# A change to a kernel

A Trainium2 kernel in raw Bass. Each change is traced through the code before it is run; then its result is given, and at the end why.

## The inputs

From the reference program:

~~~python
kernel_name = 'mk_early_fusion_d1_tok_img1024_r4_9099bf'
~~~

The reference program's inputs, by name, type and shape:

~~~text
x: float32 [16, 64, 256, 4]
txt: float32 [16, 32, 256]
L0_tok_Wq_w: float32 [64, 64]
L0_tok_Wq_b: float32 [64]
L0_tok_Wk_w: float32 [64, 64]
L0_tok_Wk_b: float32 [64]
L0_tok_Wv_w: float32 [64, 64]
L0_tok_Wv_b: float32 [64]
L0_tok_w_bias: float32 [256, 256]
L0_tok_out_w: float32 [256, 256]
L0_tok_out_b: float32 [256]
L0_tok_ln_g: float32 [256]
L0_tok_ln_b: float32 [256]
L0_tok_local_mask: bool [256, 256]
L0_attn_Wq: float32 [256, 256]
L0_attn_bq: float32 [256]
L0_attn_Wk: float32 [256, 256]
L0_attn_bk: float32 [256]
L0_attn_Wv: float32 [256, 256]
L0_attn_bv: float32 [256]
L0_attn_Wo: float32 [256, 256]
L0_attn_bo: float32 [256]
L0_ffn_W_exp: float32 [256, 1024]
L0_ffn_b_exp: float32 [1024]
L0_ffn_up_weights: float32 [10, 512, 2, 2]
L0_ffn_up_bias: float32 [1024]
L0_ffn_down_weights: float32 [10, 512, 2, 2]
L0_ffn_W_con: float32 [1024, 256]
L0_ffn_b_con: float32 [256]
L0_ffn_down_bias: float32 [256]
~~~

## The kernel

This version passes the check below. Parts that the changes do not touch are left out, as marked.

~~~python
from contextlib import ExitStack
import concourse.bass as bass
import numpy as np
from concourse import mybir
ALU = mybir.AluOpType
ACT = mybir.ActivationFunctionType
F32 = mybir.dt.float32
F32R = mybir.dt.float32r
BF16 = mybir.dt.bfloat16
U8 = mybir.dt.uint8
U32 = mybir.dt.uint32
AX_X = mybir.AxisListType.X
P = 128
BATCH, C, L, H = 16, 64, 256, 4
LT = 32
S = L + LT
D = C * H
NH, HD = 16, 16
HID = 1024
STAGES = 10
TILES = BATCH * L // P + BATCH * LT // P
IMG_TILES = BATCH * L // P
EPS = 1e-5
MASKED = -1e30
KEEP = 3e38
SLOTS_Q = (0, 0, 0, 1, 1, 2)
SLOTS_K = (0, 1, 2, 0, 1, 0)
SR = HD * len(SLOTS_Q)
NPARTS = 3
M_COLS = 2 * NH + 4
# ... lines 31 to 36 stand in the diff
FF_STEPS = TILES * P // FF_TOK
IN_BLOCK = 7
PATHS = 8 * (2 * P - 2)
def stage_columns(stage, inputs_free):
    n = 2 ** (IN_BLOCK - stage) if inputs_free else 2 ** (stage + 1)
    return 8 * (n - 2), n
class Batch:
    def __init__(self, n, half, parity):
        self.n, self.half, self.parity = n, half, parity
        self.fixed = isinstance(n, int)
class Turn:
    def __init__(self, loop, start, count=BATCH):
        self.loop, self.start, self.count = loop, start, count
    def is_step(self, n):
        return self.loop is None and self.start == n
    def batch(self, lag):
        c = self.start - lag
        if self.loop is None:
            return Batch(c, c // 2, c % 2) if 0 <= c < self.count else None
        return Batch(self.loop * 2 + c, self.loop + c // 2, c % 2)
def run_steps(eng, step, peel, count, lags, first=0):
    for i in range(first, peel):
        step(Turn(None, i, count))
    with eng.Fori(0, (count - peel) // 2) as loop:
        for u in range(2):
            step(Turn(loop, peel + u, count))
    for i in range(count, count + lags):
        step(Turn(None, i, count))
def wait_since(eng, sem, value):
    if isinstance(value, int) and value <= 0:
        return
    eng.wait_ge(sem, value)
def apart(eng, passed):
    eng.sem_inc(passed, 1)
def split_product(pe, out, a, b, start=True, stop=True, check=False):
    pe.matmul(out, a[0], b[0], start=start, stop=False, skip_group_check=check)
    pe.matmul(out, a[0], b[1], start=False, stop=False, skip_group_check=check)
    return pe.matmul(out, a[1], b[0], start=False, stop=stop, skip_group_check=check)
def build(nc, io):
    ctx = ExitStack()
    with ctx:
        def sb(name, shape, dt=F32, where=ctx):
            return where.enter_context(nc.sbuf_tensor(name, shape, dt))
        def sem(name):
            return ctx.enter_context(nc.semaphore(name))
        class K:
            pass
        k = K()
        k.io = io
        k.sem, k.sb = sem, sb
        k.psum = ctx.enter_context(nc.psum_tensor("psum", [P, 8, 512], F32))
        k.passed_sp, k.passed_dve, k.passed_pool = sem("passed_sp"), sem("passed_dve"), sem("passed_pool")
        k.h_all = sb("h_all", [P, TILES, D])
        k.h_ready = sem("h_ready")
        k.h_done = sem("h_done")
        k.stat_txt = sb("stat_txt", [LT, BATCH, 2])
        k.ident = sb("ident", [P, P])
        k.ident_bf = sb("ident_bf", [P, P], BF16)
        k.mask_q = sb("mask_q", [P, 512], BF16)
        k.mask_txt = sb("mask_txt", [P, LT], BF16)
        k.keep_txt = sb("keep_txt", [P, LT])
        k.half_neg = sb("half_neg", [P, 64])
        k.rows = sb("rows", [P, 7, D])
        k.w_att = [sb(f"w_att_{x}", [P, 4, 2, D], F32R) for x in ("hi", "lo")]
        k.b_qk = sb("b_qk", [P, 2, 2])
        with ExitStack() as early:
            k.table = {x: sb(f"table_{x}", [P, HID * D // P], F32, early) for x in ("up", "dn")}
            k.fold_dn = [sb(f"fold_dn_{i}", [P, 8, D], F32, early) for i in range(2)]
        k.w_up = [sb(f"w_up_{x}", [P, 2, 8, P], F32R) for x in ("hi", "lo")]
        k.w_dn = [sb(f"w_dn_{x}", [P, 8, D], F32R) for x in ("hi", "lo")]
        k.b_gelu = sb("b_gelu", [P, 8])
        k.parts_dram = nc.dram_tensor("parts_dram", (2, 2, NPARTS, HD, 8, 2 * S), BF16, kind="Internal").ap()
        k.mrow_dram = nc.dram_tensor("mrow_dram", (2, NPARTS, M_COLS, P), BF16, kind="Internal").ap()
# ... lines 110 to 116 stand in the diff
            k.w_out = [sb(f"w_out_{x}", [P, 2, D], F32R, mixing) for x in ("hi", "lo")]
            mixing_phase = mix_tokens(nc, k, mixing)
            preparing = prepare(nc, k, mixing)
        with ExitStack() as own:
            feeding = feed_forward(nc, k, own)
        with ExitStack() as own:
            attending = attend(nc, k, own)
            run_phases(nc, preparing, mixing_phase, attending, feeding)
def run_phases(nc, *phases):
    with nc.Block() as block:
        @block.sync
        def _(sp):
            for phase in phases:
                phase["sync"](sp)
        @block.scalar
        def _(act):
            for phase in phases:
                phase["scalar"](act)
        @block.vector
        def _(dve):
            for phase in phases:
                phase["vector"](dve)
        @block.tensor
        def _(pe):
            for phase in phases:
                phase["tensor"](pe)
        @block.gpsimd
        def _(pool):
            for phase in phases:
                phase["gpsimd"](pool)
def prepare(nc, k, own):
    sb, sem, io = lambda n, s, d=F32: k.sb(n, s, d, own), k.sem, k.io
    cols = {"up": UP_COLS, "dn": D}
    fold = {"up": [sb(f"fold_up_{i}", [P, 8, UP_COLS]) for i in range(2)], "dn": k.fold_dn}
    table = {x: k.table[x][:, 0:PATHS] for x in cols}
    cross = sb("cross", [P, N_CROSS, UP_COLS])
# ... lines 153 to 158 stand in the diff
    raw_mask = sb("raw_mask", [P, 2, L // 4], U32)
    masked_ew = sb("masked_ew", [P, 2, L])
    raw_bq = sb("raw_bq", [P, 1])
    raw_bqk = sb("raw_bqk", [P, 2, 2])
    up_bias = sb("up_bias", [P, 8])
    txt = sb("txt", [P, 4, D])
    txt_stats = sb("txt_stats", [P, 4, 6])
    txt_mv = sb("txt_mv", [P, 4, 2])
    txt_ve = sb("txt_ve", [P, 4])
    k.txt_rn = sb("txt_rn", [P, 4, 2])
    k.zeroed = sem("raw_zeroed")
    coef_in = sem("coef_in")
    fold_in = {x: sem(f"fold_in_{x}") for x in cols}
    table_in = {x: sem(f"table_in_{x}") for x in cols}
    path_steps = {x: sem(f"path_steps_{x}") for x in cols}
    block_ps = {x: sem(f"block_ps_{x}") for x in cols}
    crossed = sem("crossed")
    folded = sem("folded")
    tok_in, att_in, out_in, ew_in, small_in, txt_in = (
        sem(x) for x in ("tok_in", "att_in", "out_in", "ew_in", "small_in", "txt_in"))
    split_hi, k.split_lo = sem("split_hi"), sem("split_lo")
    mask_steps, tri_copied = sem("mask_steps"), sem("tri_copied")
    ew_masked, small_done = sem("ew_masked"), sem("small_done")
    stats_txt, k.rn_txt, k.stat_moved = sem("stats_txt"), sem("rn_txt"), sem("stat_moved")
    up_turned, up_hi, k.up_lo, dn_hi, k.dn_lo = (
# ... lines 184 to 201 stand in the diff
        sp.dma_start(txt[:], io["txt"].rearrange("(t p) d -> p t d", p=P)).then_inc(txt_in, 16)
# ... lines 203 to 220 stand in the diff
            if n == 5:
                k.mix_first["x_hi"](act)
            if x == "dn" and i == 0:
                act.wait_ge(fold_in[x], 16)
            for f in range(8):
                if i:
                    act.wait_ge(folded, 8 * order[x, i - 1] + (f ^ bit) + 1)
                elif x == "up":
                    act.wait_ge(block_ps["up"], (f ^ bit) + 1)
                wait_since(act, folded, 8 * n + f + 1 - N_CROSS)
                act.activation(cross[:, f % N_CROSS, 0:cols[x]], unit(x, i, f ^ bit), ACT.Copy,
                               scale=coef[x][:, s - IN_BLOCK, f, 1:2]).then_inc(crossed, 1)
        act.wait_ge(ew_masked, 1)
        act.activation(k.ew[:], masked_ew[:], ACT.Exp).then_inc(act_done, 1)
        act.wait_ge(block_ps["dn"], 8)
        act.activation(k.w_dn[0][:].rearrange("p f c -> p (f c)"), k.psum[:, 0:4].rearrange("p b c -> p (b c)"),
                       ACT.Copy).then_inc(dn_hi, 1)
        for a in range(2):
            act.wait_ge(up_turned, a + 1)
            act.activation(k.w_up[0][:, a].rearrange("p c q -> p (c q)"),
                           k.psum[:, 4 + 2 * a:6 + 2 * a].rearrange("p b c -> p (b c)"), ACT.Copy).then_inc(up_hi, 1)
    def vector(dve):
        def multiply_paths(x):
            free_in = x == "dn"
            stages = list(range(IN_BLOCK))[::-1] if free_in else list(range(IN_BLOCK))
            dve.wait_ge(table_in[x], 16)
            at, n = stage_columns(stages[0], free_in)
            for i, s in enumerate(stages[1:]):
                to, m = stage_columns(s, free_in)
                if i:
                    dve.wait_ge(path_steps[x], i)
                before = table[x][:, at:at + 8 * n].rearrange("p (f n) -> p f n", f=8)
                if free_in:
                    before, split = before.unsqueeze(3).broadcast_to([P, 8, n, 2]), "p (f n b) -> p f n b"
                else:
                    before, split = before.unsqueeze(2).broadcast_to([P, 8, 2, n]), "p (f b n) -> p f b n"
                dve.tensor_tensor(table[x][:, to:to + 8 * m].rearrange(split, f=8, b=2), before,
                                  table[x][:, to:to + 8 * m].rearrange(split, f=8, b=2), ALU.mult).then_inc(path_steps[x], 1)
                at, n = to, m
        dve.memset(raw_tok[:], 0.0).then_inc(k.zeroed, 1)
# ... lines 261 to 269 stand in the diff
            if n == 4:
                multiply_paths("dn")
            if n == 5:
                dve.wait_ge(txt_in, 16)
                for t in range(4):
                    dve.bn_stats(txt_stats[:, t], txt[:, t]).then_inc(stats_txt, 1)
                dve.wait_ge(stats_txt, 4)
                for t in range(4):
                    dve.bn_aggr(txt_mv[:, t], txt_stats[:, t]).then_inc(stats_txt, 1)
            for f in range(8):
                dve.wait_ge(crossed, 8 * n + (f | 1 if (x, i) == ("up", 0) else f) + 1)
                if i:
                    dve.wait_ge(folded, 8 * order[x, i - 1] + f + 1)
                elif x == "up":
                    dve.wait_ge(block_ps["up"], f + 1)
                dve.scalar_tensor_tensor(
                    out=fold[x][(i + 1) % 2][:, f, :], in0=unit(x, i, f), scalar=coef[x][:, s - IN_BLOCK, f, 0:1],
                    in1=cross[:, f % N_CROSS, 0:cols[x]], op0=ALU.mult, op1=ALU.add).then_inc(folded, 1)
        dve.wait_ge(small_in, 48)
        dve.wait_ge(folded, 8 * (order["up", LAST] + 1))
        dve.tensor_tensor(k.b_gelu[:], fold["up"][(LAST + 1) % 2][:, :, D], up_bias[:], ALU.add).then_inc(k.dn_lo, 1)
        dve.wait_ge(dn_hi, 1)
        dve.tensor_tensor(k.w_dn[1][:].rearrange("p f c -> p (f c)"), k.psum[:, 0:4].rearrange("p b c -> p (b c)"),
                          k.w_dn[0][:].bitcast(F32).rearrange("p f c -> p (f c)"), ALU.subtract).then_inc(k.dn_lo, 1)
        for a in range(2):
            dve.wait_ge(up_hi, a + 1)
            flat = lambda w: w[:, a].rearrange("p c q -> p (c q)")
            dve.tensor_tensor(flat(k.w_up[1]), k.psum[:, 4 + 2 * a:6 + 2 * a].rearrange("p b c -> p (b c)"),
                              flat(k.w_up[0]).bitcast(F32), ALU.subtract).then_inc(k.up_lo, 1)
    def tensor(pe):
        def through_block(x, f):
            at, n = stage_columns(IN_BLOCK - 1 if x == "up" else 0, x == "dn")
            out = k.psum[:, f, 0:UP_COLS] if x == "up" else k.psum[:, f // 2, D * (f % 2):D * (f % 2) + D]
            pe.matmul(out, table[x][:, at + n * f:at + n * (f + 1)], fold[x][0 if x == "up" else (LAST + 1) % 2][:, f, :],
                      start=True, stop=True).then_inc(block_ps[x], 1)
        pe.wait_ge(path_steps["up"], IN_BLOCK - 1)
        pe.wait_ge(fold_in["up"], 16)
        for f in range(8):
            through_block("up", f)
        pe.wait_ge(path_steps["dn"], IN_BLOCK - 1)
        pe.wait_ge(folded, 8 * (order["dn", LAST] + 1))
        for f in range(8):
            through_block("dn", f)
        pe.wait_ge(folded, 8 * (order["up", LAST] + 1))
        pe.wait_ge(mask_steps, 2)
        for a in range(2):
            for f in range(8):
                last = pe.transpose(k.psum[:, 4 + 2 * a + f // 4, P * (f % 4):P * (f % 4) + P],
                                    fold["up"][(LAST + 1) % 2][:, f, P * a:P * a + P], k.ident[:])
            last.then_inc(up_turned, 1)
    def gpsimd(pool):
        pool.memset(k.ident[:], 1.0).then_inc(mask_steps, 1)
        pool.wait_ge(mask_steps, 1)
        pool.affine_select(out=k.ident[:], in_=k.ident[:], compare_op=ALU.is_equal, fill=0.0, base=0,
                           pattern=[[-1, P]], channel_multiplier=1).then_inc(mask_steps, 1)
        pool.memset(k.mask_q[:], 0.0)
        pool.memset(k.keep_txt[:], KEEP).then_inc(mask_steps, 1)
        pool.wait_ge(mask_steps, 3)
        pool.tensor_scalar(k.ident_bf[:], k.ident[:], 1.0, 0.0, ALU.mult, ALU.add).then_inc(mask_steps, 1)
        pool.affine_select(out=k.mask_q[:].rearrange("p (r k) -> p r k", r=4),
                           in_=k.mask_q[:].rearrange("p (r k) -> p r k", r=4), compare_op=ALU.is_ge,
                           fill=MASKED, base=0, pattern=[[0, 4], [-1, P]], channel_multiplier=1).then_inc(mask_steps, 1)
        for j in range(4):
            pool.wait_ge(mask_steps, 5 + j)
            pool.affine_select(out=k.keep_txt[LT * j:LT * j + LT], in_=k.keep_txt[LT * j:LT * j + LT],
                               compare_op=ALU.is_ge, fill=0.0, base=0, pattern=[[1, LT]],
                               channel_multiplier=-1).then_inc(mask_steps, 1)
        pool.wait_ge(mask_steps, 9)
        pool.memset(k.mask_txt[:], 0.0).then_inc(tri_copied, 1)
        for j in range(4):
            pool.wait_ge(tri_copied, 1 + j)
# ... lines 341 to 355 stand in the diff
        k.mix_first["x_lo"](pool)
        pool.wait_ge(stats_txt, 8)
        pool.wait_ge(k.zeroed, 3)
        pool.tensor_scalar(txt_ve[:], txt_mv[:, :, 1], 1.0, EPS, ALU.mult, ALU.add).then_inc(small_done, 1)
        pool.tensor_scalar(k.txt_rn[:, :, 1], txt_mv[:, :, 0], -1.0, 0.0, ALU.mult, ALU.add).then_inc(small_done, 1)
        pool.wait_ge(small_done, 2)
        pool.tensor_tensor(k.txt_rn[:, :, 0], txt_ve[:], k.half_neg[:, 0:4], ALU.pow).then_inc(k.rn_txt, 1)
        pool.wait_ge(k.rn_txt, 1)
        pool.tensor_tensor(k.txt_rn[:, :, 1], k.txt_rn[:, :, 1], k.txt_rn[:, :, 0], ALU.mult).then_inc(k.rn_txt, 1)
        pool.wait_ge(small_in, 48)
        pool.tensor_scalar(k.b_qk[:, 0], raw_bqk[:, 0], HD ** -0.5, 0.0, ALU.mult, ALU.add)
        pool.tensor_scalar(k.b_qk[:, 1], raw_bqk[:, 1], 1.0, 0.0, ALU.mult, ALU.add).then_inc(small_done, 1)
        pool.tensor_tensor(k.rows[:, 5], k.rows[:, 5], k.rows[:, 6], ALU.add).then_inc(small_done, 1)
        pool.wait_ge(att_in, 64)
        for w in range(4):
            split(k.w_att[0][:, w], k.w_att[1][:, w], raw_att[:, w], 4 + w)
    return {"sync": sync, "scalar": scalar, "vector": vector, "tensor": tensor, "gpsimd": gpsimd}
OUT_B, LN_G, LN_B, ATT_BV, ATT_BO, FF_B = range(6)
def mix_tokens(nc, k, own):
    sb, sem, io = lambda n, s, d=F32: k.sb(n, s, d, own), k.sem, k.io
    x_raw = sb("x_raw", [P, 2, 2, L])
    x_hi = sb("x_hi", [P, 2, 2, L], F32R)
    x_lo = sb("x_lo", [P, 2, 2, L], F32R)
    xt_raw = sb("xt_raw", [P, 2, 2, D])
    xtb = sb("xtb", [P, 2, D])
    ek = sb("ek", [P, 2, 2, D])
    ekv = sb("ekv", [P, 2, 2, D])
    eq = sb("eq", [P, 512])
    den = sb("den", [P, 512])
    rec = sb("rec", [P, 512])
    y = sb("y", [P, 2, L])
    y_hi = sb("y_hi", [P, 2, L], F32R)
    y_lo = sb("y_lo", [P, 2, L], F32R)
    h1 = sb("h1", [P, 2, D])
    st1 = sb("st1", [P, 2, 6])
    mv1 = sb("mv1", [P, 2, 2])
    ve1 = sb("ve1", [P, 2])
    rn1 = sb("rn1", [P, 2, 2])
    z = sb("z", [P, 2, D])
    zg = sb("zg", [P, 2, D])
    x_loaded = [sem(f"x_loaded{i}") for i in range(2)]
    xt_loaded = [sem(f"xt_loaded{i}") for i in range(2)]
    names = ("x_hi_ready x_lo_ready q_ps kv_ps ek_ready nd_ps den_ready rec_ready "
             "y_hi_ready y_lo_ready out_ps xtb_ready st1_ready mv1_ready ve1_ready rstd1_ready rn1_ready "
             "z_ready zg_ready").split()
    s = {n: sem("mix_" + n) for n in names}
    k.ekv_ready, k.eq_ready, k.y_ready, k.h1_ready = (sem("mix_" + n) for n in ("ekv_ready", "eq_ready", "y_ready", "h1_ready"))
    QB, KVB, OUTB = 0, 1, 5
    NUMB, DENB = (3, 6), (4, 7)
    bank = lambda i: k.psum[:, i]
    def row(i):
        return k.rows[:, i].unsqueeze(1).broadcast_to([P, 2, D])
    def round_x(act, b):
        act.wait_ge(x_loaded[b.parity], (b.half + 1) * 16)
        wait_since(act, s["q_ps"], b.n - 1)
        act.activation(x_hi[:, b.parity], x_raw[:, b.parity], ACT.Copy).then_inc(s["x_hi_ready"], 1)
    def rest_x(pool, b):
        pool.wait_ge(s["x_hi_ready"], b.n + 1)
        wait_since(pool, s["q_ps"], b.n - 1)
        pool.tensor_tensor(x_lo[:, b.parity], x_raw[:, b.parity], x_hi[:, b.parity].bitcast(F32),
                           ALU.subtract).then_inc(s["x_lo_ready"], 1)
    def starts(b):
        return b and b.fixed and b.n == 0
    first = Batch(0, 0, 0)
    k.mix_first = {"x_hi": lambda act: round_x(act, first), "x_lo": lambda pool: rest_x(pool, first)}
    def sync(sp):
        def step(turn):
            if b := turn.batch(0):
                wait_since(sp, s["x_lo_ready"], b.n - 1)
                apart(sp, k.passed_sp)
                sp.dma_start(x_raw[:, b.parity].rearrange("p a l -> p (a l)"), io["x"][b.n] if b.fixed else
                             io["x"][bass.ds(b.n, 1)].rearrange("o p c -> (o p) c")).then_inc(x_loaded[b.parity], 16)
            if b := turn.batch(3):
                wait_since(sp, s["xtb_ready"], b.n - 1)
                apart(sp, k.passed_sp)
                src = io["xt"][bass.ds(b.n, 1)].rearrange("o (t p) d -> p (o t) d", p=P)
                sp.dma_start(xt_raw[:, b.parity], src).then_inc(xt_loaded[b.parity], 16)
        run_steps(sp, step, 6, BATCH, 3)
    def scalar(act):
        act.wait_ge(k.split_lo, 3)
        def step(turn):
# ... lines 437 to 448 left out
            if b := turn.batch(1):
                act.wait_ge(s["kv_ps"], b.n + 1)
                wait_since(act, s["nd_ps"], b.n - 1)
                act.activation(ek[:, b.parity].rearrange("p t (a c) -> p t a c", a=2),
                               k.psum[:, KVB:KVB + 2].rearrange("p t (a v c) -> p t a v c", a=2, v=2)[:, :, :, 0],
                               ACT.Exp).then_inc(s["ek_ready"], 1)
            if b := turn.batch(2):
                act.wait_ge(s["q_ps"], b.n + 1)
                wait_since(act, s["den_ready"], b.n)
                act.activation(eq[:], bank(QB), ACT.Exp, bias=k.nb_q[:], scale=-1.0).then_inc(k.eq_ready, 1)
# ... lines 459 to 463 left out
    def vector(dve):
        def step(turn):
            if turn.is_step(BATCH):
                k.attend_first["stats"](dve)
            if turn.is_step(BATCH + 4):
                k.attend_first["rest_xt"](dve)
            if b := turn.batch(3):
                dve.wait_ge(k.eq_ready, b.n + 1)
                dve.wait_ge(s["nd_ps"], b.n + 1)
                wait_since(dve, s["rec_ready"], b.n)
                dve.scalar_tensor_tensor(out=den[:], in0=eq[:], scalar=1.0, in1=bank(DENB[b.parity]),
                                         op0=ALU.add, op1=ALU.mult).then_inc(s["den_ready"], 1)
                dve.wait_ge(s["den_ready"], b.n + 1)
                wait_since(dve, k.y_ready, b.n)
                dve.reciprocal(rec[:], den[:]).then_inc(s["rec_ready"], 1)
                dve.wait_ge(s["rec_ready"], b.n + 1)
                wait_since(dve, s["y_lo_ready"], b.n)
                dve.tensor_tensor(y[:].rearrange("p a l -> p (a l)"), bank(NUMB[b.parity]), rec[:],
                                  ALU.mult).then_inc(k.y_ready, 1)
            if b := turn.batch(4):
                dve.wait_ge(s["out_ps"], b.n + 1)
                dve.wait_ge(s["xtb_ready"], b.n + 1)
                wait_since(dve, s["z_ready"], b.n)
                dve.tensor_tensor(h1[:].rearrange("p t d -> p (t d)"), bank(OUTB),
                                  xtb[:].rearrange("p t d -> p (t d)"), ALU.add).then_inc(k.h1_ready, 1)
                dve.wait_ge(k.h1_ready, b.n + 1)
                wait_since(dve, s["mv1_ready"], b.n * 2)
                for t in range(2):
                    dve.bn_stats(st1[:, t], h1[:, t]).then_inc(s["st1_ready"], 1)
                dve.wait_ge(s["st1_ready"], b.n * 2 + 2)
                wait_since(dve, s["rn1_ready"], b.n)
                apart(dve, k.passed_dve)
                for t in range(2):
                    dve.bn_aggr(mv1[:, t], st1[:, t]).then_inc(s["mv1_ready"], 1)
            if b := turn.batch(1):
                dve.wait_ge(s["ek_ready"], b.n + 1)
                dve.tensor_tensor(ekv[:, b.parity].rearrange("p t (a c) -> p t a c", a=2),
                                  k.psum[:, KVB:KVB + 2].rearrange("p t (a v c) -> p t a v c", a=2, v=2)[:, :, :, 1],
                                  ek[:, b.parity].rearrange("p t (a c) -> p t a c", a=2),
                                  ALU.mult).then_inc(k.ekv_ready, 1)
        run_steps(dve, step, 6, BATCH, 5)
    def tensor(pe):
        pe.wait_ge(k.split_lo, 3)
        pe.wait_ge(k.zeroed, 3)
        pe.wait_ge(k.dn_lo, 2)
        def step(turn):
            if b := turn.batch(4):
                pe.wait_ge(s["y_hi_ready"], b.n + 1)
                pe.wait_ge(s["y_lo_ready"], b.n + 1)
                wait_since(pe, k.h1_ready, b.n)
                for t in range(2):
                    for a in range(2):
                        last = split_product(pe, k.psum[:, OUTB, D * t:D * t + D],
                                             [v[:, a, P * t:P * t + P] for v in (y_hi, y_lo)],
                                             [w[:, a] for w in k.w_out], start=a == 0, stop=a == 1)
                last.then_inc(s["out_ps"], 1)
            if b := turn.batch(2):
                wait_since(pe, k.eq_ready, b.n)
                x = (x_hi[:, b.parity], x_lo[:, b.parity])
                for a in range(2):
                    last = split_product(pe, k.psum[:, QB, L * a:L * a + L], [w[:, 0] for w in k.w_tok],
                                         [v[:, a] for v in x])
                last.then_inc(s["q_ps"], 1)
            if b := turn.batch(1):
                pe.wait_ge(s["x_hi_ready"], b.n + 1)
                pe.wait_ge(s["x_lo_ready"], b.n + 1)
# ... lines 530 to 537 stand in the diff
                                             [w[:, 1:3].rearrange("p v c -> p (v c)") for w in k.w_tok],
                                             start=False, stop=a == 1)
                last.then_inc(s["kv_ps"], 1)
            if b := turn.batch(2):
                pe.wait_ge(k.ekv_ready, b.n + 1)
                wait_since(pe, k.y_ready, b.n - 1)
                for src, out in ((ek, DENB[b.parity]), (ekv, NUMB[b.parity])):
                    for a in range(2):
                        for t in range(2):
                            last = pe.matmul(k.psum[:, out, L * a:L * a + L], src[:, b.parity, t, P * a:P * a + P],
                                             k.ew[:, t], start=t == 0, stop=t == 1)
                last.then_inc(s["nd_ps"], 1)
        run_steps(pe, step, 6, BATCH, 4)
    def gpsimd(pool):
        def step(turn):
            if turn.is_step(BATCH + 1):
                k.attend_first["moments"](pool)
            if b := turn.batch(4):
                pool.wait_ge(xt_loaded[b.parity], (b.half + 1) * 16)
                wait_since(pool, k.h1_ready, b.n)
                pool.tensor_tensor(xtb[:], xt_raw[:, b.parity], row(OUT_B), ALU.add).then_inc(s["xtb_ready"], 1)
            if b := turn.batch(5):
                pool.wait_ge(s["z_ready"], b.n + 1)
                wait_since(pool, k.h_ready, b.n)
                pool.tensor_tensor(zg[:], z[:], row(LN_G), ALU.mult).then_inc(s["zg_ready"], 1)
                pool.wait_ge(s["zg_ready"], b.n + 1)
                pool.tensor_tensor(k.h_all[:, bass.ds(b.n * 2, 2), :], zg[:], row(LN_B),
                                   ALU.add).then_inc(k.h_ready, 1)
            if (b := turn.batch(0)) and not starts(b):
                rest_x(pool, b)
            if b := turn.batch(3):
                pool.wait_ge(s["y_hi_ready"], b.n + 1)
                wait_since(pool, s["out_ps"], b.n)
                pool.tensor_tensor(y_lo[:], y[:], y_hi[:].bitcast(F32), ALU.subtract).then_inc(s["y_lo_ready"], 1)
            if b := turn.batch(4):
                pool.wait_ge(s["mv1_ready"], b.n * 2 + 2)
                wait_since(pool, s["z_ready"], b.n)
                apart(pool, k.passed_pool)
                pool.tensor_scalar(ve1[:], mv1[:, :, 1], 1.0, EPS, ALU.mult, ALU.add).then_inc(s["ve1_ready"], 1)
                pool.tensor_scalar(rn1[:, :, 1], mv1[:, :, 0], -1.0, 0.0, ALU.mult, ALU.add)
                pool.wait_ge(s["ve1_ready"], b.n + 1)
                pool.tensor_tensor(rn1[:, :, 0], ve1[:], k.half_neg[:, 0:2], ALU.pow).then_inc(s["rstd1_ready"], 1)
                pool.wait_ge(s["rstd1_ready"], b.n + 1)
                pool.tensor_tensor(rn1[:, :, 1], rn1[:, :, 1], rn1[:, :, 0], ALU.mult).then_inc(s["rn1_ready"], 1)
        run_steps(pool, step, 6, BATCH, 5)
    return {"sync": sync, "scalar": scalar, "vector": vector, "tensor": tensor, "gpsimd": gpsimd}
def attend(nc, k, own):
    sb, sem, io = lambda n, s, d=F32: k.sb(n, s, d, own), k.sem, k.io
    head = [(i % 2) * 8 + i // 2 for i in range(NH)]
    q_st = [sb(f"q_st{i}", [SR + NPARTS, NH, S], BF16) for i in range(2)]
    k_st = [sb(f"k_st{i}", [SR + NPARTS, NH, S], BF16) for i in range(2)]
    qk = sb("qk", [P, 2, 2, S])
    qk_rest = sb("qk_rest", [P, 2, 2, S])
    parts = sb("parts", [P, NPARTS, 2, 2 * S], BF16)
    prob = sb("prob", [P, HSLOTS, W_KT1 + S])
    txt_in = sb("txt_in", [LT, D])
    txt_res = sb("txt_res", [LT, D])
    xn = sb("xn", [P, 3, D])
    xt_hi = [sb(f"xt_hi{i}", [P, 2, S], F32R) for i in range(2)]
    xt_lo = [sb(f"xt_lo{i}", [P, 2, S], F32R) for i in range(2)]
    xt_txt4 = [[sb(f"xt_txt4_{x}{i}", [P, 2, 4, LT], F32R) for x in ("hi", "lo")] for i in range(2)]
    v_aug = [sb(f"v_aug{i}", [P, 3, NH, 2 * HD]) for i in range(2)]
    prob_txt = sb("prob_txt", [P, GROUPS, LT])
# ... lines 601 to 616 left out
    names = ("txt_loaded res_loaded xn_ready xnT_ps xnT_hi xnT_lo q_ps k_ps v_ps qk_ready part_h rest_h part_m rest_m "
# ... lines 618 to 620 left out
             "h_txt_stored ones_set st_ready mv_ready ve_ready rstd_ready rn_ready").split()
# ... lines 622 to 627 left out
    bank = lambda i: k.psum[:, i]
# ... lines 629 to 639 left out
    def moments(pool, b):
# ... lines 641 to 647 left out
        pool.tensor_tensor(out[:, :, 0], ve[:], k.half_neg[:, 0:2], ALU.pow).then_inc(s["rstd_ready"], 1)
        pool.wait_ge(s["rstd_ready"], b.n + 1)
        pool.tensor_tensor(out[:, :, 1], out[:, :, 1], out[:, :, 0], ALU.mult).then_inc(s["rn_ready"], 1)
    def normalise(act, b):
        if starts(b):
            act.wait_ge(k.stat_moved, 64)
            act.wait_ge(k.split_lo, 7)
# ... lines 655 to 666 left out
    def rest_xt(dve, b):
        dve.wait_ge(s["xnT_hi"], b.n + 1)
        wait_since(dve, s["v_ps"], b.n - 1)
        hi, lo = xt_hi[b.parity], xt_lo[b.parity]
        dve.tensor_tensor(lo[:], k.psum[:, 0:2, 0:S], hi[:].bitcast(F32), ALU.subtract).then_inc(s["xnT_lo"], 1)
        dve.wait_ge(s["xnT_lo"], b.n * 3 + 1)
        for dst, src in zip(xt_txt4[b.parity], (hi, lo)):
# ... lines 674 to 682 left out
    def sync(sp):
# ... lines 684 to 687 left out
        def step(turn):
            if b := turn.batch(0):
# ... lines 690 to 693 left out
                sp.dma_start(txt_in[:], io["txt"][bass.ds(b.n * LT, LT), :]).then_inc(s["txt_loaded"], 16)
            if b := turn.batch(4):
# ... lines 696 to 699 left out
                sp.dma_start(txt_res[:], io["txt"][bass.ds(b.n * LT, LT), :]).then_inc(s["res_loaded"], 16)
# ... lines 701 to 710 left out
            if b := turn.batch(1):
# ... lines 712 to 723 left out
                for first, n in ((0, 3), (3, 2), (5, 1)):
                    to = slice(HD * first, HD * (first + n))
# ... lines 726 to 736 left out
    def scalar(act):
        def leave_qk(b):
            for x, base, ps, scale in ((0, 0, "q_ps", HD ** -0.5), (1, 4, "k_ps", 1.0)):
# ... lines 740 to 744 left out
                for a in range(2):
                    last = act.activation(qk[:, x, a], k.psum[:, base + a, 0:S], ACT.Identity,
                                          bias=k.b_qk[:, x, a:a + 1], scale=scale)
# ... lines 748 to 759 left out
        def exps(b, g):
            if g == 0:
                act.wait_ge(s["stt_ps"], b.n + 1)
                wait_since(act, s["ctx_ps"], b.n * GROUPS)
                act.activation(prob_txt[:].rearrange("p g q -> p (g q)"), k.psum[:, 7, 0:GROUPS * LT],
                               ACT.Exp).then_inc(s["expt_done"], 1)
            wait_since(act, s["ctx_ps"], b.n * GROUPS + (g - 1))
            for j in range(4):
                i = 4 * g + j
                act.wait_ge(s["st_ps"], b.n * NH + (i + 1))
                act.activation(prob[:, i % HSLOTS], k.psum[:, SCORE_BANKS[i % 3], 0:W_KT1 + S], ACT.Exp).then_inc(s["exp_done"], 1)
# ... lines 771 to 798 left out
    def vector(dve):
# ... lines 800 to 819 left out
        def rest_ct(b):
            dve.wait_ge(s["ctxT_hi"], b.n + 1)
            wait_since(dve, s["o_ps"], b.n)
            dve.tensor_tensor(ct_lo[:], k.psum[:, 2:4, 0:S], ct_hi[:].bitcast(F32), ALU.subtract).then_inc(s["ctxT_lo"], 1)
        def leave_v(b):
# ... lines 825 to 827 left out
            bias = k.rows[:, ATT_BV].rearrange("p (h c) -> p h c", h=NH)
# ... lines 829 to 832 left out
        def split3(b, half):
            flat = lambda t: t[:].rearrange("p x a q -> p (x a q)")
            part = lambda i: parts[:, i].rearrange("p x q -> p (x q)")
            if half == 0:
                dve.wait_ge(s["part_h"], b.n + 1)
                wait_since(dve, s["parts_ready"], b.n)
                dve.tensor_tensor(flat(qk_rest), flat(qk), part(0), ALU.subtract).then_inc(s["rest_h"], 1)
            else:
# ... lines 841 to 843 left out
                dve.tensor_tensor(part(2), flat(qk_rest), part(1), ALU.subtract).then_inc(s["parts_ready"], 1)
# ... lines 845 to 863 left out
        def split_maxima(b):
# ... lines 865 to 869 left out
            dve.tensor_tensor(nmax_rest[:], nmax[:], mparts[:, 0], ALU.subtract).then_inc(s["mr_h"], 1)
# ... lines 871 to 873 left out
            dve.tensor_tensor(mparts[:, 2], nmax_rest[:], mparts[:, 1], ALU.subtract).then_inc(s["mp_ready"], 1)
# ... lines 875 to 908 left out
    def tensor(pe):
        pe.wait_ge(k.split_lo, 7)
# ... lines 911 to 974 left out
        def scores_for_max(b, g, which):
            q, kk = q_st[b.parity], k_st[b.parity]
            heads = range(4 * g, 4 * g + 4)
            if which == 0:
# ... lines 979 to 982 left out
                pe.matmul(bank(0), k.ident_bf[:], k.mask_q[:], start=True, stop=False, skip_group_check=True)
# ... lines 984 to 1007 left out
        def scores_transposed(b, pair):
            q, kk = q_st[b.parity], k_st[b.parity]
            rows = slice(0, SR + NPARTS)
            if pair == 0:
# ... lines 1012 to 1016 left out
                for h in range(NH):
                    j = h % 4
                    last = pe.matmul(k.psum[LT * j:LT * j + LT, 7, LT * (h // 4):LT * (h // 4) + LT],
                                     kk[rows, h, L:S], q[rows, h, L:S], start=True, stop=True)
                last.then_inc(s["stt_ps"], 1)
            for h in (2 * pair, 2 * pair + 1):
# ... lines 1023 to 1027 left out
                pe.matmul(out[:, 0:W_KT1], kk[rows, h, P:L], q[rows, h, P:S], start=True, stop=True)
                pe.matmul(out[:, W_KT1:W_KT1 + S], kk[rows, h, 0:P], q[rows, h, 0:S], start=True,
# ... lines 1030 to 1086 left out
    def gpsimd(pool):
# ... lines 1088 to 1095 left out
        def step(turn):
            if b := turn.batch(4):
                pool.wait_ge(s["res_loaded"], b.n * 16 + 16)
                wait_since(pool, k.h_done, b.n)
                pool.tensor_tensor(hb[:], k.h_all[:, bass.ds(b.n * 2, 2), :],
                                   k.rows[:, ATT_BO].unsqueeze(1).broadcast_to([P, 2, D]), ALU.add)
                pool.tensor_tensor(hb_txt[:], txt_res[:], k.rows[0:LT, ATT_BO], ALU.add).then_inc(s["hb_ready"], 1)
# ... lines 1103 to 1125 left out
ORDER = "s0 m0 s1 m1 m2 s2 m3 s3 v0 m4 m5 s4 m6 s5 v1 m7 s6 m8 s7 m9 v2 m10 m11 v3".split()
STATS_AT, NORMALISE_AT, TURN_AT = 1, 3, 5
def feed_forward(nc, k, own):
    sb, sem, io = lambda n, s, d=F32: k.sb(n, s, d, own), k.sem, k.io
# ... lines 1130 to 1135 left out
    xt = [[sb(f"ff_xt_{x}{i}", [P, 2, FF_TOK], F32R) for x in ("hi", "lo")] for i in range(2)]
# ... lines 1137 to 1141 left out
    names = ("txt_in st_ready mv_ready ve_ready rstd_ready rn_ready xn_ready xnT_ps xnT_hi xnT_lo u_ps g_ready g_hi g_lo "
             "y_ps hb_ready out_ready").split()
# ... lines 1144 to 1157 left out
    def rest_xt(dve, b):
        for a in range(2):
            dve.wait_ge(s["xnT_hi"], b.n * 2 + (a + 1))
            wait_since(dve, s["u_ps"], (b.n - 1) * 8)
            dve.tensor_tensor(xt[b.parity][1][:, a], k.psum[:, XT[a]], xt[b.parity][0][:, a].bitcast(F32),
                              ALU.subtract).then_inc(s["xnT_lo"], 1)
# ... lines 1164 to 1182 left out
    def moments(pool, b):
# ... lines 1184 to 1189 left out
        pool.tensor_tensor(rn[:, :, 0], ve[:], k.half_neg[:, 0:T], ALU.pow).then_inc(s["rstd_ready"], 1)
# ... lines 1191 to 1195 left out
        pool.tensor_tensor(hb[:, b.parity], k.h_all[:, bass.ds(b.n * T, T), :],
                           k.rows[:, FF_B].unsqueeze(1).broadcast_to([P, T, D]), ALU.add).then_inc(s["hb_ready"], 1)
    def sync(sp):
        sp.dma_start(k.h_all[:, IMG_TILES:], k.h_txt_dram.rearrange("(t p) d -> p t d", p=P)).then_inc(s["txt_in"], 16)
        def step(turn):
            if b := turn.batch(1):
                sp.wait_ge(s["out_ready"], b.n + 1)
                u = b.parity
                if b.fixed and b.n == FF_STEPS - 1:
                    for t in range(T):
                        for j in range(4):
                            sp.dma_start(io["out"][4 * t + j, L:S], out[LT * j:LT * j + LT, u, t]).then_inc(stored[u], 16)
                else:
                    apart(sp, k.passed_sp)
                    for j in range(2):
                        dst = io["out"][bass.ds(b.n * 2 + j, 1), 0:L].rearrange("o (t p) d -> p (o t) d", p=P)
                        sp.dma_start(dst, out[:, u, 2 * j:2 * j + 2]).then_inc(stored[u], 16)
        run_steps(sp, step, 5, FF_STEPS, 1, first=1)
# ... lines 1214 to 1228 left out
    def vector(dve):
# ... lines 1230 to 1240 left out
        def step(turn):
            next_b, b, last_b = turn.batch(0), turn.batch(1), turn.batch(2)
            for c in range(8):
                if b:
# ... lines 1245 to 1248 left out
                    dve.tensor_tensor(g_lo[:, c % 2], g[:, c % 2], g_hi[:, c % 2].bitcast(F32), ALU.subtract).then_inc(s["g_lo"], 1)
# ... lines 1250 to 1256 left out
    def tensor(pe):
# ... lines 1258 to 1269 left out
        def up(b, c):
# ... lines 1271 to 1276 left out
        def step(turn):
# ... lines 1278 to 1280 left out
            for c in range(8):
                if b:
                    up(b, c)
# ... lines 1284 to 1303 left out
def block_coefficients(weights, transposed):
    unit = np.arange(8)[None, :] * P + np.arange(P)[:, None]
    out = np.empty((P, STAGES - IN_BLOCK, 8, 2), weights.dtype)
    for s in range(IN_BLOCK, STAGES):
        other = unit ^ (1 << s)
        out[:, s - IN_BLOCK, :, 0] = stage_weight(weights, s, unit, unit)
        out[:, s - IN_BLOCK, :, 1] = stage_weight(weights, s, other, unit) if transposed else stage_weight(weights, s, unit, other)
    return out
def path_table(weights, inputs_free):
    out = np.empty((P, PATHS), weights.dtype)
    p, f = np.arange(P)[:, None, None], np.arange(8)[None, :, None] * P
    for s in range(IN_BLOCK):
        at, n = stage_columns(s, inputs_free)
        free = np.arange(n)[None, None, :]
        low = (1 << s) - 1
        output, inp = (p, free << s) if inputs_free else (free, p)
        before = f + ((inp & ~low) | (output & low))
        after = (before & ~(1 << s)) | (output & (1 << s))
        out[:, at:at + 8 * n] = stage_weight(weights, s, after, before).reshape(P, 8 * n)
    return out
def kernel(x, txt, L0_tok_Wq_w, L0_tok_Wq_b, L0_tok_Wk_w, L0_tok_Wk_b, L0_tok_Wv_w, L0_tok_Wv_b, L0_tok_w_bias,
# ... lines 1325 to 1331 left out
    arrays = {
        "x": x.reshape(BATCH, C, L, 2, 2).transpose(0, 4, 1, 3, 2).reshape(BATCH, P, 2 * L),
        "xt": x.transpose(0, 2, 3, 1).reshape(BATCH, L, D),
        "txt": a(txt).reshape(BATCH * LT, D),
        "w_tok": np.stack([a(w).T for w in (L0_tok_Wq_w, L0_tok_Wk_w, L0_tok_Wv_w)]),
        "b_tok_rows": np.stack([np.tile(a(b), 4) for b in (L0_tok_Wq_b, L0_tok_Wk_b, L0_tok_Wv_b)]),
        "b_tok_q": np.tile(a(L0_tok_Wq_b), 2).reshape(P, 1),
        "ew": a(L0_tok_w_bias).T,
        "mask": np.ascontiguousarray(a(L0_tok_local_mask).T).view(np.uint32),
        "w_out": a(L0_tok_out_w),
        "rows": np.stack([a(v) for v in (L0_tok_out_b, L0_tok_ln_g, L0_tok_ln_b, L0_attn_bv, L0_attn_bo, L0_ffn_b_con,
                                         L0_ffn_down_bias)]),
        "w_att": np.stack([a(v) for v in (L0_attn_Wq, L0_attn_Wk, L0_attn_Wv, L0_attn_Wo)]),
        "b_qk": np.stack([a(v).reshape(2, P) for v in (L0_attn_bq, L0_attn_bk)]).transpose(2, 0, 1),
# ... lines 1346 to 1349 left out
        "table_up": path_table(a(L0_ffn_up_weights), False),
        "table_dn": path_table(a(L0_ffn_down_weights), True),
        "up_bias": a(L0_ffn_up_bias).reshape(8, P).T,
    }
    nc = bacc.Bacc("TRN2", target_bir_lowering=False, num_devices=1)
    io, feeds = {}, {}
    for name, v in arrays.items():
        v = np.ascontiguousarray(v)
        feeds[f"in_{name}"] = v
        io[name] = nc.dram_tensor(f"in_{name}", v.shape, mybir.dt.from_np(v.dtype), kind="ExternalInput").ap()
    io["out"] = nc.dram_tensor("out_h", (BATCH, S, D), F32, kind="ExternalOutput").ap()
    build(nc, io)
    return run_bass_kernel_spmd(nc, [feeds], core_ids=[0]).results[0]["out_h"]
~~~

## The check

Each version is built for the chip and then run in the instruction-level simulator with its race detector on. The run must end, and the outputs must be finite and agree with the reference within bounds. A version can fail by a data race, a semaphore race, a deadlock, NaN or inf, wrong values, a read of memory that it has not written, or a refusal by the build. The simulator fills memory that was never written with NaN and refuses most reads of bytes that still belong to an earlier tile. The race detector takes semaphore waits and drains, with what follows from them, as order. Queue order serves between TensorE's matmuls and transposes, except in the row-tile case below; on another engine it does not order a compute instruction's write after an earlier compute instruction's read, whatever the distance. It also counts as data races, when nothing orders them, two engines on one PSUM bank and 32-partition quadrant, reads included; two matmuls from different row tiles of one tiling mode into one bank and quadrant; and two Pool instructions in which different Q7 cores both read or both write the same 16 partitions, the cores being counted from each operand's start partition. A wait on an engine's compute instruction covers its earlier compute instructions. Most reads of SBUF or PSUM bytes last written under another tensor's name are refused, padding included.

## Change 1, to the kernel above

~~~diff
--- before.py
+++ after.py
@@ -31,6 +31,7 @@
 GROUPS = 4
 W_KT1 = S - P
 UP_COLS = D + 1
+LOW_ROW = 32
 N_CROSS = 4
 HSLOTS = 8
 FF_TOK = 512
@@ -110,7 +111,7 @@
         k.h_txt_dram = nc.dram_tensor("h_txt_dram", (BATCH * LT, D), F32, kind="Internal").ap()
         with ExitStack() as mixing:
             k.w_tok = [sb(f"w_tok_{x}", [P, 3, P], F32R, mixing) for x in ("hi", "lo")]
-            k.b_kv = [sb(f"b_kv_{x}", [P, 512], F32R, mixing) for x in ("hi", "lo")]
+            k.b_kv = sb("b_kv", [P, 512], F32R, mixing)
             k.ones = sb("ones", [P, P], F32R, mixing)
             k.nb_q = sb("nb_q", [P, 1], F32, mixing)
             k.ew = sb("ew", [P, 2, L], F32, mixing)
@@ -153,6 +154,7 @@
     coef = {x: sb(f"coef_{x}", [P, STAGES - IN_BLOCK, 8, 2]) for x in cols}
     raw_tok = sb("raw_tok", [P, 3, P])
     raw_kv = sb("raw_kv", [P, 512])
+    warm = sb("warm", [P, 1])
     raw_att = sb("raw_att", [P, 4, 2, D])
     raw_out = sb("raw_out", [P, 2, D])
     raw_ew = sb("raw_ew", [P, 2, L])
@@ -184,18 +186,31 @@
         sem(x) for x in ("up_turned", "up_hi", "up_lo", "dn_hi", "dn_lo"))
     act_done = sem("prep_act_done")
     steps = []
-    for i in range(STAGES - IN_BLOCK):
-        steps += [("dn", i, STAGES - 1 - i), ("up", i, IN_BLOCK + i)]
+    for x, i in (("dn", 0), ("dn", 1), ("up", 0), ("dn", 2), ("up", 1), ("up", 2)):
+        steps.append((x, i, STAGES - 1 - i if x == "dn" else IN_BLOCK + i))
     order = {(x, i): n for n, (x, i, _) in enumerate(steps)}
     LAST = STAGES - IN_BLOCK - 1
     def unit(x, i, f):
         return k.psum[:, f, 0:UP_COLS] if x == "up" and i == 0 else fold[x][i % 2][:, f, :]
     def sync(sp):
-        sp.dma_start(table["up"][:], io["table_up"]).then_inc(table_in["up"], 16)
         for x in ("dn", "up"):
             sp.dma_start(coef[x][:], io[f"coef_{x}"]).then_inc(coef_in, 16)
         sp.dma_start(fold["dn"][0][:], io["w_con"].rearrange("(f p) c -> p f c", p=P)).then_inc(fold_in["dn"], 16)
+        sp.dma_start(table["up"][:], io["table_up"]).then_inc(table_in["up"], 16)
         sp.dma_start(fold["up"][0][:], io["w_exp"].rearrange("(f p) c -> p f c", p=P)).then_inc(fold_in["up"], 16)
+        sp.wait_ge(k.zeroed, 2)
+        for j in range(2):
+            for w in range(3):
+                sp.dma_start(raw_tok[C * j:C * j + C, w, C * j:C * j + C], io["w_tok"][w]).then_inc(tok_in, 16)
+        for r in (0, LOW_ROW):
+            for v in range(2):
+                sp.dma_start(raw_kv[r:r + 1, :].rearrange("o (a v b c) -> o v a b c", a=2, v=2, b=2)[:, v].rearrange("o a b c -> o a (b c)"),
+                             io["b_tok_rows"][1 + v:2 + v]).then_inc(tok_in, 16)
+        sp.dma_start(raw_bq[:], io["b_tok_q"]).then_inc(tok_in, 16)
+        sp.dma_start(raw_ew[:], io["ew"].rearrange("(t p) q -> p t q", p=P)).then_inc(ew_in, 16)
+        sp.dma_start(raw_mask[:], io["mask"].rearrange("(t p) q -> p t q", p=P)).then_inc(ew_in, 16)
+        sp.dma_start(raw_bqk[:], io["b_qk"]).then_inc(small_in, 16)
+        sp.dma_start(up_bias[:], io["up_bias"]).then_inc(small_in, 16)
         sp.dma_start(table["dn"][:], io["table_dn"]).then_inc(table_in["dn"], 16)
         sp.dma_start(k.rows[:], io["rows"].partition_broadcast(P)).then_inc(small_in, 16)
         sp.dma_start(raw_out[:], io["w_out"].rearrange("(a p) n -> p a n", p=P)).then_inc(out_in, 16)
@@ -203,18 +218,8 @@
         for w in range(4):
             sp.dma_start(raw_att[:, w], io["w_att"][w].rearrange("(a p) n -> p a n", p=P)).then_inc(att_in, 16)
     def scalar(act):
-        act.wait_ge(k.zeroed, 2)
-        for j in range(2):
-            for w in range(3):
-                act.dma_start(raw_tok[C * j:C * j + C, w, C * j:C * j + C], io["w_tok"][w]).then_inc(tok_in, 16)
-        for v in range(2):
-            act.dma_start(raw_kv[0:1, :].rearrange("o (a v b c) -> o v a b c", a=2, v=2, b=2)[:, v].rearrange("o a b c -> o a (b c)"),
-                          io["b_tok_rows"][1 + v:2 + v]).then_inc(tok_in, 16)
-        act.dma_start(raw_bq[:], io["b_tok_q"]).then_inc(tok_in, 16)
-        act.dma_start(raw_ew[:], io["ew"].rearrange("(t p) q -> p t q", p=P)).then_inc(ew_in, 16)
-        act.dma_start(raw_mask[:], io["mask"].rearrange("(t p) q -> p t q", p=P)).then_inc(ew_in, 16)
-        act.dma_start(raw_bqk[:], io["b_qk"]).then_inc(small_in, 16)
-        act.dma_start(up_bias[:], io["up_bias"]).then_inc(small_in, 16)
+        act.wait_ge(k.zeroed, 3)
+        act.activation(warm[:], k.half_neg[:, 0:1], ACT.Exp)
         act.wait_ge(coef_in, 32)
         for n, (x, i, s) in enumerate(steps):
             bit = 1 << (s - IN_BLOCK)
@@ -261,9 +266,10 @@
         dve.memset(raw_kv[:], 0.0).then_inc(k.zeroed, 1)
         dve.memset(k.ones[:].bitcast(F32), 1.0)
         dve.memset(k.half_neg[:], -0.5).then_inc(k.zeroed, 1)
-        multiply_paths("up")
         dve.wait_ge(coef_in, 32)
         for n, (x, i, s) in enumerate(steps):
+            if n == 1:
+                multiply_paths("up")
             if n == 3:
                 dve.wait_ge(ew_in, 32)
                 dve.tensor_tensor(masked_ew[:], raw_ew[:], raw_mask[:].bitcast(U8), ALU.mult).then_inc(ew_masked, 1)
@@ -341,15 +347,16 @@
             pool.affine_select(out=k.mask_txt[LT * j:LT * j + LT], in_=k.mask_txt[LT * j:LT * j + LT],
                                compare_op=ALU.is_ge, fill=MASKED, base=0, pattern=[[-1, LT]],
                                channel_multiplier=1).then_inc(tri_copied, 1)
-        def split(hi, lo, raw, n):
+        def split(hi, lo, raw, n, rows=slice(0, P)):
             pool.tensor_scalar(hi, raw, 1.0, 0.0, ALU.mult, ALU.add).then_inc(split_hi, 1)
             pool.wait_ge(split_hi, n)
-            pool.tensor_tensor(lo, raw, hi.bitcast(F32), ALU.subtract).then_inc(k.split_lo, 1)
+            pool.tensor_tensor(lo, raw[rows], hi[rows].bitcast(F32), ALU.subtract).then_inc(k.split_lo, 1)
         pool.wait_ge(tri_copied, 5)
         pool.wait_ge(k.zeroed, 2)
-        pool.wait_ge(tok_in, 16 * 9)
+        pool.wait_ge(tok_in, 16 * 11)
         split(k.w_tok[0][:], k.w_tok[1][:], raw_tok[:], 1)
-        split(k.b_kv[0][:], k.b_kv[1][:], raw_kv[:], 2)
+        low = slice(LOW_ROW, 2 * LOW_ROW)
+        split(k.b_kv[:], k.b_kv[low], raw_kv[:], 2, low)
         pool.tensor_scalar(k.nb_q[:], raw_bq[:], -1.0, 0.0, ALU.mult, ALU.add)
         pool.wait_ge(out_in, 16)
         split(k.w_out[0][:], k.w_out[1][:], raw_out[:], 3)
@@ -530,8 +537,7 @@
                 wait_since(pe, k.ekv_ready, b.n)
                 x = (x_hi[:, b.parity], x_lo[:, b.parity])
                 for t in range(2):
-                    pe.matmul(bank(KVB + t), k.ones[:], k.b_kv[0][:], start=True, stop=False)
-                    pe.matmul(bank(KVB + t), k.ones[:], k.b_kv[1][:], start=False, stop=False)
+                    pe.matmul(bank(KVB + t), k.ones[:], k.b_kv[:], start=True, stop=False)
                     for a in range(2):
                         last = split_product(pe, k.psum[:, KVB + t, 2 * P * a:2 * P * a + 2 * P],
                                              [v[:, a, P * t:P * t + P] for v in x],
~~~

### Trace

1. The hunks, in order.
- `LOW_ROW = 32` is added.
- `k.b_kv` becomes one `[P, 512]` F32R tile instead of a hi/lo pair.
- `warm` `[P, 1]` is added.
- `steps` becomes dn0, dn1, up0, dn2, up1, up2 (it was dn0, up0, dn1, up1, dn2, up2). This touches `order`, `crossed`, `folded`, `cross`, PSUM banks 0-7 and `block_ps`.
- SP issues `table["up"]` later and takes over ScalarE's DMAs behind `zeroed >= 2`. The bias rows go to partitions 0 and 32 of `raw_kv`.
- ScalarE loses its DMAs and gains `wait_ge(k.zeroed, 3)` and an Exp into `warm`.
- `multiply_paths("up")` moves to `n == 1`.
- `split` gains `rows`, `tok_in` waits for 16*11, and the low part goes in place into `k.b_kv[32:64]`.
- One bias matmul per KV bank replaces two.

2. Does `tok_in` add up? 6 `raw_tok` + 2×2 `raw_kv` + 1 `raw_bq` = 11 DMAs = 176, which is Pool's wait. `ew_in` keeps 2 DMAs (32). `small_in` keeps `raw_bqk`, `up_bias` and `rows` (48). Every wait is at the full count. `sp.wait_ge(k.zeroed, 2)` covers the first two VectorE instructions, the memsets of `raw_tok` and `raw_kv`, so it passes at once and orders the DMAs after the zeroing.

3. The bias value. Pool's `tensor_scalar` writes all 128 partitions of `b_kv`: hi(b) in rows 0 and 32, zero elsewhere. After `split_hi >= 2`, `tensor_tensor` reads `raw_kv[32:64]` and `b_kv[32:64]` and writes `b_kv[32:64]`. Row 32 becomes b − hi(b) and rows 33-63 stay 0. All operands start at partition 32. The ones matmul sums partitions: hi + lo. PE reads after `split_lo >= 3`, which covers it.

4. Do different Q7 cores meet on the same partitions? Counted from the start, partitions 32-63 fall to cores 0-1 in the low instruction and to cores 2-3 in full-height ones. Against the earlier read of `raw_kv` and write of `b_kv`, `pool.wait_ge(split_hi, n)` with n = 2 gives order. The `w_tok` low instruction before it, and the `nb_q` and `w_out` instructions after it, touch other tensors. Read as applying to the same bytes, the rule is met; the mask loops that start at `LT * j` are guarded the same way, by a wait on the earlier writer.

5. `warm`: ScalarE reads `half_neg[:, 0:1]` after `zeroed >= 3`, the increment of that memset. exp(−0.5) is finite, the bias is left at its default, and nothing reads `warm`. Its neighbour is a Copy into `cross` behind `coef_in >= 32`, sharing no bytes. Could `warm`'s bytes be rewritten by a later phase unordered? Later ScalarE increments (`dn_hi`, `up_hi`) cover it as they cover the other ScalarE accesses of this phase.

6. New order: dn0=0, dn1=1, up0=2, dn2=3, up1=4, up2=5. ScalarE's `cross` slot guard is `folded >= 8n + f − 3`: for n=0, f=4 it is 1; for n=5, f=7 it is 44. It depends on n only. Input waits use `order`: dn1 (s=8, bit 2) waits `folded >= (f^2)+1`; dn2 waits 8+(f^1)+1; up1 waits 16+(f^2)+1; up2 waits 32+(f^4)+1. Each names the producing step.

7. Is there a cycle at dn1, which directly follows dn0? ScalarE n=1, f=0 needs `folded >= 3` and `>= 5`; f=5 needs 8 and 10. VectorE n=0 needs only `crossed <= 8`, so it finishes. At n=1 it runs `multiply_paths("up")`, needing only `table_in["up"]`, a DMA issued before SP's wait. Then f=0, 1 need `crossed` 9, 10. At n=5, f=0 needs `folded >= 37`, from VectorE n=4, f=4, needing `crossed >= 37`, issued earlier. No cycle.

8. `block_ps["up"]`: PE waits `path_steps["up"] >= 6`, now raised at the start of VectorE's n=1; it is first needed at n=2. PE's dn blocks wait `folded >= 32` and `path_steps["dn"] >= 6` (raised at n=4). `round_x` at n=5 needs `x_loaded`, issued after SP's preparation DMAs, which wait on nothing further.

9. Write after read on `fold["dn"]`. At dn1 VectorE writes `fold[0][f]`, read at n=0 by ScalarE (`crossed >= 8+f+1` covers all eight) and by VectorE f (`folded >= f+1`). At dn2 it writes `fold[1][f]`: `crossed >= 24+f+1`, `folded >= 8+f+1`. up2 writes `fold["up"][1][f]`, read at n=4: `crossed >= 41+f`, `folded >= 33+f`. `fold["up"][0]`, read by PE, is overwritten at up1 after VectorE's waits `block_ps["up"] >= f+1` at n=2. All closed.

10. PSUM banks at up0 (n=2, bit 1). ScalarE f reads bank f^1 and VectorE f reads bank f. VectorE waits `crossed >= 16 + (f|1) + 1`, so both ScalarE reads of the pair are complete. Each reader waits for its bank's `block_ps`. The dn blocks write banks 0-3 after `folded >= 8*(3+1) = 32`; the up0 reads end at `folded` 24 and `crossed` 24, which VectorE awaited before. The transposes into banks 4-7 wait `folded >= 48`.

11. Which waits leave with the reorder? The dn blocks used to wait `folded >= 40`, now 32; they read `fold["dn"][1]`, complete at 32. ScalarE's copy of banks 0-3 waits `block_ps["dn"] >= 8`, and VectorE's waits `dn_hi`. `b_gelu` waits `folded >= 48` as before. Mixing's PE waits `dn_lo >= 2`. `masked_ew` at n=3 waits `ew_in >= 32`, now fed from SP, so only timing moves. ScalarE's dropped `zeroed >= 2` is replaced by a stronger wait.

12. Aliased memory: `k.table` and `k.fold_dn` are freed before `w_up` and `w_dn` are allocated, so those bytes overlap. `w_dn[0]` is written after `block_ps["dn"] >= 8`, which follows all PE reads of both tables and of `fold["dn"]`, and `folded >= 32`. It also follows `path_steps["dn"] >= 6`, covering VectorE's earlier instructions. `w_up` and `b_gelu` follow `folded >= 48`.

13. Layout: the mixing scope shrinks by 2048 bytes less the size of `warm`, so space is no issue. Feed-forward and attend tiles start at the same base, but mixing tiles shift under them. The early attend work (`attend_first`) writes while mixing is ending; its guards and tile list are left out, so the overlap cannot be traced.

14. Accumulation: the single `start=True` matmul writes all 512 columns of the bank, setting every written bit, and the `start=False` products add. The Trainium skill, "PSUM — Partial Sum Buffer", states that a matmul without the first flag adds where the bit is set.

15. No fault follows from the printed lines. The riskiest new access is the in-place Pool write of `k.b_kv[32:64]` by other cores than the full-height write, closed by `pool.wait_ge(split_hi, n)`. The shifted layout of step 13 is the untraced remainder and would appear as a data race. The forecast is a pass.

Verdict before the run: it passes the check (chance of passing: 72 in 100).

### Result

The version failed with a data race.

~~~text
RaceCondition: Serialization hazard (Pool instruction with Q7 core 0 reading SBUF partitions 32-47 then Pool instruction with Q7 core 2 reading SBUF partitions 32-47): the earlier instruction is Pool instruction #24 and engine Pool is only synchronized with Pool instructions through #23 when the current instruction issues; two Q7 cores both reading, or both writing, the same 16 SBUF partitions at the same time can corrupt data and hang the Pool engine (seen on trn2 hardware). Make the Pool engine wait for the earlier instruction's completion before it issues the current one.
Earlier instruction:
I-8180 :  PL TensorTensor wait:S[split_hi]>=2 out=[dt.float32r@b_kv_set+16384:[[512, 32], [1, 512]]] in=[dt.float32@raw_kv_set+16384:[[512, 32], [1, 512]], dt.float32@b_kv_set+16384:[[512, 32], [1, 512]]] op=AluOpType.subtract  update:S[split_lo]++1
Current instruction:
I-8181 :  PL TensorScalarPtr out=[dt.float32@nb_q_set:[[1, 128], [1, 1]]] in=[dt.float32@raw_bq_set:[[1, 128], [1, 1]], -1, 0] op0=AluOpType.mult reverse0=False op1=AluOpType.add reverse1=False apply_transpose=False is_tensor_scalar_addr=False is_scalar_tensor_tensor=False is_tensor_tensor_scan=False negate_second_output=False 
~~~

## Trying a fix

The earlier instruction, #24, is the low subtraction `split(k.b_kv[:], k.b_kv[low], raw_kv[:], 2, low)`: offset 16384 is row 32 of 512 columns, so cores 0 and 1 serve partitions 32-63. The current one is the full-height `k.nb_q` scaling, in which cores 2 and 3 serve those partitions. The only wait near is `split_hi >= 2`, which covers #23, the rounding into `b_kv`, before #24. The hazard counts partitions, not tensors, so step 4's reading by bytes is wrong. Before the change both instructions started at partition 0. Pool must wait for #24 itself, whose increment is the second of `split_lo`. Directly before `nb_q` is the first place that needs it, and it serves `w_out` as well. The printed mask loops wait on each predecessor, and `tri_copied >= 5` ends them.

~~~diff
--- before.py
+++ after.py
@@ -358,4 +358,5 @@
         low = slice(LOW_ROW, 2 * LOW_ROW)
         split(k.b_kv[:], k.b_kv[low], raw_kv[:], 2, low)
+        pool.wait_ge(k.split_lo, 2)
         pool.tensor_scalar(k.nb_q[:], raw_bq[:], -1.0, 0.0, ALU.mult, ALU.add)
         pool.wait_ge(out_in, 16)
~~~

Pool alone raises `split_lo`, once per split, so the value 2 is reached exactly when the low subtraction completes; both its reads and its write are then ordered before `nb_q` and all later Pool work. The wait depends on nothing after it, so it adds no deadlock, and later increments follow it in Pool's order. What remains is a second fault hidden by the first, most likely from the new step order or the shifted mixing tiles. Chance of passing: 83 in 100.

The patched version passed the check.

The check passes, which bears out the cause; the patched version was not run on a chip. The wait cures the fault, since Pool no longer issues the `nb_q` instruction beside the low subtraction. Moving the `nb_q` line above the `b_kv` split, with the wait before the `w_out` split, should also serve, but that was not run. No hidden second fault appeared.

## Why change 1 failed

The check's statement gives the rule: Pool instructions race when different Q7 cores both read or both write the same 16 partitions, counted from each operand's start partition. It names no tensor. Before the change, equal start partitions protected these lines. The message reports the hazard on trn2, and the Trainium skill, "GPSIMD Engine Reference", agrees that consecutive Pool instructions are no barrier between cores. This pair was not run on a chip.

The trace in hindsight. Step 4 asked the right question and counted the cores correctly, but dismissed the neighbours because they "touch other tensors" and closed with "Read as applying to the same bytes, the rule is met". That narrowing was assumed; the check speaks of "the same 16 partitions" with no condition on bytes.

The mask loops cited as support pointed the other way. `pool.wait_ge(mask_steps, 9)` stands before the memset of `mask_txt`, a different tensor from `keep_txt`, and `pool.wait_ge(tri_copied, 5)` stands before the splits.

Step 15 named the right instruction but closed only the side before it, with `pool.wait_ge(split_hi, n)`. The side after it was open until the patched version. The counts in steps 2 and 6 to 11 hold on recount. The shifted layout that step 13 left untraced raised no race in the passing run.

To carry over. When a change moves the start partition of a Pool instruction's operand, compare it with the Pool instructions before and after it that no completion wait separates from it. Where different Q7 cores, counted from each operand's start partition, would both read or both write the same 16 partitions, a completion wait or an explicit drain must stand between the two instructions, even where they touch different tensors.
